# A change to a kernel

A Trainium2 kernel in raw Bass. Each change is traced through the code before it is run; then its result is given, and at the end why.

## The inputs

The reference program's inputs, by name, type and shape:

~~~text
x: float32 [32, 56, 128]
ctx_1024: float32 [32, 1500, 128]
mask_BxS2_bk0: bool [32, 1500]
L0_attn_in_proj_w: float32 [512, 128]
L0_attn_A_log: float32 [256, 16]
L0_attn_B_mat: float32 [256, 16]
L0_attn_C_mat: float32 [256, 16]
L0_attn_out_proj_w: float32 [128, 256]
L0_attn_ln_w: float32 [128]
L0_attn_ln_b: float32 [128]
L0_xattn_ln_x_g: float32 [128]
L0_xattn_ln_x_b: float32 [128]
L0_xattn_ln_l_g: float32 [128]
L0_xattn_ln_l_b: float32 [128]
L0_xattn_q_gamma: float32 [64]
L0_xattn_k_gamma: float32 [64]
L0_xattn_W_q: float32 [128, 128]
L0_xattn_W_kv: float32 [128, 256]
L0_xattn_W_out: float32 [128, 128]
L0_xattn_b_out: float32 [128]
L0_ffn_router_w: float32 [8, 128]
L0_ffn_w1: float32 [128, 1024]
L0_ffn_w2: float32 [1024, 128]
L1_attn_norm_scale: float32 [128]
L1_attn_in_proj_w: float32 [128, 512]
L1_attn_in_proj_b: float32 [512]
L1_attn_out_proj_w: float32 [256, 128]
L1_attn_out_proj_b: float32 [128]
L1_attn_dt_in_w: float32 [256, 64]
L1_attn_dt_in_b: float32 [64]
L1_attn_dt_out_w: float32 [64, 256]
L1_attn_dt_out_b: float32 [256]
L1_attn_b_proj_w: float32 [256, 16]
L1_attn_b_proj_b: float32 [16]
L1_attn_c_proj_w: float32 [256, 16]
L1_attn_c_proj_b: float32 [16]
L1_attn_conv_kernel: float32 [4, 256]
L1_attn_conv_bias: float32 [256]
L1_attn_a_log: float32 [256, 16]
L1_attn_d: float32 [256]
L1_attn_dt_bias: float32 [256]
L1_xattn_Wq: float32 [128, 128]
L1_xattn_bq: float32 [128]
L1_xattn_Wkv: float32 [128, 256]
L1_xattn_bkv: float32 [256]
L1_xattn_Wp: float32 [128, 128]
L1_xattn_bp: float32 [128]
L1_ffn_gate_weight: float32 [8, 128]
L1_ffn_e_score_correction_bias: float32 [8]
L1_ffn_gate_proj: float32 [8, 64, 128]
L1_ffn_up_proj: float32 [8, 64, 128]
L1_ffn_down_proj: float32 [8, 128, 64]
~~~

## The kernel

This version passes the check below. Parts that the changes do not touch are left out, as marked.

~~~python
from contextlib import ExitStack, contextmanager
from dataclasses import dataclass
import numpy as np
import concourse.bass as bass
from concourse import mybir
ALU = mybir.AluOpType
ACT = mybir.ActivationFunctionType
F32 = mybir.dt.float32
BF16 = mybir.dt.bfloat16
U8 = mybir.dt.uint8
AX = mybir.AxisListType.X
RMAX = bass.bass_isa.ReduceOp.max
P = 128
B, L, D = 32, 56, 128
T = B * L
T2 = 2 * L
NT = T // T2
NC = 4
CH = T // NC
BC = B // NC
TPC = NT // NC
# ... lines 22 to 24 left out
KP = 125
KT = S2 // KP
NX0 = 4
NX = 8
E = 8
NEG = -(2.0 ** 100)
LN_EPS = 1e-5
RMS_EPS = 1e-6
# ... lines 33 to 35 left out
        self.sem, self.base = sem, 0
# ... lines 37 to 47 left out
    def sb(self, name, shape, dt=F32):
        return self.ctx.enter_context(self.nc.sbuf_tensor(name, shape, dt))
    def kept_sem(self, name):
        return self.ctx.enter_context(self.nc.semaphore(name))
    def sem(self, name):
        if self.lent is None:
            return self.kept_sem(name)
        self.lent.append(self.nc.alloc_semaphore(name=name))
        return self.lent[-1]
# ... lines 57 to 63 left out
        def sb(name, shape, dt=F32):
            return ctx.enter_context(core.nc.sbuf_tensor(f"{stage}_{name}", shape, dt))
# ... lines 66 to 70 left out
    core.lent = []
# ... lines 72 to 75 left out
    core.lent = None
# ... lines 77 to 79 left out
def over(ap, shape):
    return ap.broadcast_to(shape)
def stage_constants(core):
    nc = core.nc
    core.ident = core.sb("ident", [P, P])
    core.ident2 = core.sb("ident2", [P, P])
    core.ones = core.sb("ones", [P, P])
    core.eps_ln = core.sb("eps_ln", [P, 1])
    core.eps_rms = core.sb("eps_rms", [P, 1])
    core.selector = core.sb("selector", [P, 32, P], BF16)
    core.x_tm = core.sb("x_tm", [T2, NT, D])
    core.xT = core.sb("xT", [D, T])
def expert_weights(core):
    core.up, core.down = core.sb("w_up", [D, E, P]), core.sb("w_down", [P, E, D])
    core.route0, core.route1 = core.sb("w_route0", [D, E]), core.sb("w_route1", [D, E])
    core.route_bias = core.sb("w_route_bias", [T2, E])
    core.prob = core.sb("w_prob", [T2, NT, E])
    core.loaded0, core.loaded1 = core.sem("w_loaded0"), core.sem("w_loaded1")
# ... lines 98 to 130 left out
    sb, _ = ctx.enter_context(scope(core, "mw"))
    core.mamba = MambaWeights(
        col=sb("col", [P, H2, 12]), alog=sb("alog", [P, H2, DS]), scale=sb("scale", [D, 1]), win=sb("win", [D, 2 * INNER]),
        wdt_in=sb("wdt_in", [P, H2, MAMBA_R]), wdt_out=sb("wdt_out", [MAMBA_R, INNER]), dtb=sb("dtb", [MAMBA_R, 1]),
        wbc=sb("wbc", [P, H2, P]), bcb=sb("bcb", [P, 1]), wout=sb("wout", [P, H2, D]), bout=sb("bout", [T2, D]),
        xnT=sb("xnT", [D, T]), loaded=core.kept_sem("mw_loaded"))
# ... lines 137 to 165 left out
    sb, _ = ctx.enter_context(scope(core, "cw"))
    core.causal = CausalWeights(
        wqkv=sb("wqkv", [D, 3, D]), bqk=sb("bqk", [D, 2]), cT=sb("cT", [D, T]), wp=sb("wp", [P, D]), bv2=sb("bv2", [P, 2]),
        bp=sb("bp", [T2, D]), loaded=core.sem("cw_loaded"))
# ... lines 170 to 175 left out
                     (w.bp[:, :], d["L1_xattn_bp"].partition_broadcast(T2))):
        sp.dma_start(dst, src).then_inc(w.loaded, 16)
def stage_norm(core, name, project=None, doubled=False, rms=False, gain=None, shift=None,
               residual=True, outT=None, beside=None, ready=None, second=False, router=None, narrow=False):
    nc = core.nc
    projected, stats, moments, scales, normed, turned = (
        core.shared(s) for s in ("n_proj", "n_stats", "n_moments", "n_scales", "n_normed", "n_turned"))
    squared, roots, offsets = (core.shared(s) for s in ("n_squared", "n_roots", "n_offsets"))
    kept, logits = core.shared("n_kept"), core.shared("n_logits")
# ... lines 185 to 191 stand in the diff
        mv = sb("mv", [T2, NT, 2])
        rstd = sb("rstd", [T2, R2, NT])
        std = sb("std", [T2, R2, NT])
        offset = sb("offset", [T2, NT]) if second else None
        next_eps = sb("next_eps", [T2, 1]) if second else None
        square = sb("square", [T2, NT])
        warm = sb("warm", [T2, 1])
        def value(n):
            return y[0:T2, n // TPC, (n % TPC) * D:(n % TPC + 1) * D] if project else core.x_tm[:, n, :]
        with nc.Block() as block:
            @block.tensor
            def _(pe):
                own = (core.ident2 if doubled else core.ident)[0:T2, 0:T2]
                if router is not None:
                    pe.wait_ge(core.loaded0, LOADED0)
                for c in range(NC + 3):
                    if beside and "ahead" in beside:
# ... lines 209 to 214 left out
                    if 2 <= c < NC + 2 and outT:
                        pe.wait_ge(normed.sem, normed(c - 1))
                        for r in range(TPC):
                            last = pe.transpose(xt[:, c - 2, r * T2:(r + 1) * T2], keep[:, (c - 2) * TPC + r, :],
                                                core.ident[0:T2, 0:T2])
                        last.then_inc(turned.sem, 1)
                    if c >= 3 and router is not None:
                        pe.wait_ge(kept.sem, kept(c - 2))
                        for r in range(TPC):
                            n = (c - 3) * TPC + r
                            last = pe.matmul(xt[0:T2, c - 3, CH + r * E:CH + (r + 1) * E], core.xT[:, n * T2:(n + 1) * T2],
                                             router[:, :], start=True, stop=True)
# ... lines 227 to 232 stand in the diff
                    tiles = slice(c * TPC, (c + 1) * TPC)
                    if project:
                        ve.wait_ge(projected.sem, projected(c + 1))
                    for n in range(c * TPC, (c + 1) * TPC):
                        last = ve.bn_stats(raw[:, n, :], value(n))
                    last.then_inc(stats.sem, 1)
                    ve.wait_ge(stats.sem, stats(c + 1))
                    for n in range(c * TPC, (c + 1) * TPC):
                        last = ve.bn_aggr(mv[:, n, :], raw[:, n, :])
                    last.then_inc(moments.sem, 1)
                    if rms:
                        ve.wait_ge(moments.sem, moments(c + 1))
                        ve.tensor_tensor(square[:, tiles], mv[:, tiles, 0], mv[:, tiles, 0], ALU.mult).then_inc(squared.sem, 1)
                        ve.wait_ge(squared.sem, squared(2 * c + 1))
                        ve.tensor_tensor(mv[:, tiles, 1], mv[:, tiles, 1], square[:, tiles], ALU.add).then_inc(squared.sem, 1)
                def normalise(c):
                    tiles = slice(c * TPC, (c + 1) * TPC)
                    ve.wait_ge(roots.sem, roots(c + 1))
                    ve.reciprocal(rstd[:, :, tiles], std[:, :, tiles]).then_inc(scales.sem, 1)
                    ve.wait_ge(scales.sem, scales(c + 1))
                    if second:
                        ve.scalar_tensor_tensor(offset[:, tiles], mv[:, tiles, 0], -1.0, rstd[:, 0, tiles], ALU.mult,
                                                ALU.mult).then_inc(offsets.sem, 1)
                    for n in range(c * TPC, (c + 1) * TPC):
                        if rms:
                            last = ve.tensor_scalar(keep[:, n, :], value(n), rstd[:, 0, n:n + 1], None, ALU.mult)
                        else:
                            last = ve.tensor_scalar(keep[:, n, :], value(n), mv[:, n, 0:1], rstd[:, R2 - 1, n:n + 1], ALU.subtract, ALU.mult)
                    last.then_inc(normed.sem, 1)
                if second:
                    ve.memset(next_eps[:, :], LN_EPS * LN_EPS).then_inc(offsets.sem, 1)
                if beside and "vector" in beside:
                    beside["vector"](ve, 0)
                for c in range(NC + 1):
                    if c < NC:
                        statistics(c)
                    if c:
# ... lines 270 to 275 stand in the diff
                act.activation(warm[:, :], eps[0:T2, :], ACT.Sqrt)
                if beside and "early" in beside:
                    beside["early"](act)
                for c in range(NC + 2):
                    if c < NC:
                        if rms:
                            act.wait_ge(squared.sem, squared(2 * c + 2))
                        else:
                            act.wait_ge(moments.sem, moments(c + 1))
                        if second:
                            if c == 0:
                                act.wait_ge(offsets.sem, offsets(1))
                            act.activation(std[:, 1, c * TPC:(c + 1) * TPC], mv[:, c * TPC:(c + 1) * TPC, 1], ACT.Sqrt,
                                           bias=next_eps[:, :], scale=1.0 + LN_EPS)
                        act.activation(std[:, 0, c * TPC:(c + 1) * TPC], mv[:, c * TPC:(c + 1) * TPC, 1], ACT.Sqrt,
                                       bias=eps[0:T2, :]).then_inc(roots.sem, 1)
                    if second and 1 <= c < NC + 1:
                        act.wait_ge(offsets.sem, offsets(c + 1))
                        act.wait_ge(normed.sem, normed(c))
                        for n in range((c - 1) * TPC, c * TPC):
                            act.activation(core.x_tm[:, n, :], value(n), ACT.Identity, bias=offset[:, n:n + 1],
                                           scale=rstd[:, 0, n:n + 1])
                    if c >= 2 and outT:
                        to, view = outT(c - 2)
# ... lines 300 to 313 stand in the diff
                        act.activation(warm[:, :], eps[0:T2, :], ACT.Sigmoid)
                if router is not None:
                    act.wait_ge(logits.sem, logits(NC))
                    act.activation(core.prob[:, :, :].rearrange("p (c r) e -> p c (r e)", c=NC), xt[0:T2, :, CH:CH + TPC * E], ACT.Sigmoid)
                if beside and "last" in beside:
                    beside["last"](act)
            if beside and "sync" in beside:
                @block.sync
                def _(sp):
                    beside["sync"](sp)
            if beside and "gpsimd" in beside:
                @block.gpsimd
                def _(pool):
                    beside["gpsimd"](pool)
# ... lines 328 to 343 left out
TC = 4
NCH = L // TC
RC = 3
# ... lines 347 to 350 left out
def stage_scan(core, gated_scope):
    nc, d = core.nc, core.dram
    sb, _ = gated_scope.enter_context(scope(core, "l0s"))
    gT = core.xT, sb("gT", [P, T])
    wout = sb("wout", [P, 2, D])
    with scope(core, "l0r") as (sb2, psum2):
# ... lines 357 to 367 left out
        shift = sb2("shift", [P, NCH])
# ... lines 369 to 378 left out
        py = psum2("py", [P, 512])
# ... lines 380 to 400 left out
        def load_x(eng, tiles, sem):
            for k in range(TC):
                src = d["x"].rearrange("b (j t) d -> t b j d", t=TC)[k]
                eng.dma_start(xr[k * B:(k + 1) * B, tiles, :], src[:, tiles, :]).then_inc(sem, 16)
        kept = [("x", p) for p in range(RC + 1)]
# ... lines 406 to 411 left out
        with nc.Block() as block:
# ... lines 413 to 422 left out
            def _(pool):
                pool.memset(core.ident[:, :], 0.0).then_inc(s["const"], 1)
# ... lines 425 to 442 left out
                pool.tensor_tensor(shift[:, REST], mv[:, REST, 0], rstd[:, REST], ALU.mult).then_inc(s["shift"], 1)
                pool.wait_ge(s["shift"], 1)
                pool.tensor_scalar(shift[:, REST], shift[:, REST], -1.0, None, ALU.mult).then_inc(s["shift"], 1)
# ... lines 446 to 458 left out
            def _(pe):
                def turn(p):
                    pe.wait_ge(s["normed"], p + 1)
                    if p:
                        pe.wait_ge(s["x_kept"], kept_at("x", p) - 1)
                    for r in range(2):
                        last = pe.transpose(pg[:, r * P:(r + 1) * P], xr[:, p if r == 0 else NCH - 1 - p, :], core.ident[:, :])
                    last.then_inc(s["xturned"], 1)
# ... lines 467 to 540 left out
            def _(act):
# ... lines 542 to 546 left out
                def root(k, tiles):
                    act.wait_ge(s["moments"], k + 1)
                    if k == 0:
                        act.wait_ge(s["const"], 2)
                    act.activation(rstd[:, tiles], mv[:, tiles, 1], ACT.Ln, bias=core.eps_ln[:, :]).then_inc(s["lnv"], 1)
                    act.wait_ge(s["lnv"], k + 1)
                    act.activation(rstd[:, tiles], rstd[:, tiles], ACT.Exp, scale=-0.5).then_inc(s["rstd"], 1)
# ... lines 554 to 558 left out
                def take_turned(p):
# ... lines 560 to 562 left out
                    act.activation(xnT[:, pair_of_chunks(p), :], pg[:, 0:2 * P].rearrange("p (r x) -> p r x", r=2), ACT.Identity,
                                   bias=lnw[:, 1:2], scale=lnw[:, 0:1]).then_inc(s["xT"], 1)
                def keep(what, p):
                    act.wait_ge(s["x_made"], kept_at(what, p))
                    act.activation((xs if what == "x" else gate)[:, :, pair_of_chunks(p), :],
                                   pg[:, :].rearrange("p (h r x) -> p h r x", h=2, r=2),
                                   ACT.Copy if what == "x" else ACT.Silu).then_inc(s["x_kept"], 1)
# ... lines 570 to 584 left out
                act.wait_ge(s["turned"], 2)
                act.activation(cA[:, 0, :], pu[:, NPU - 1, 0:NG], ACT.Copy, scale=0.5).then_inc(s["got"], 1)
# ... lines 587 to 598 left out
                for c in range(NCH):
                    if c < half_way:
                        act.wait_ge(s["y_made"], c + 1)
                        act.activation(yT[:, :, pair_of_chunks(c), :],
                                       py[:, :].rearrange("p (h r x) -> p h r x", h=2, r=2), ACT.Copy).then_inc(s["y_taken"], 1)
# ... lines 604 to 617 left out
            def _(ve):
# ... lines 619 to 628 left out
                def gated(c):
                    ve.wait_ge(s["y_made"], c + 1)
                    if c == half_way:
                        ve.wait_ge(s["x_kept"], len(kept))
                    for half in range(2):
                        of = slice(half * 2 * TC * B, (half + 1) * 2 * TC * B)
                        to = gT[half][:, :].rearrange("p (b c t) -> p c t b", t=TC, b=B)[:, pair_of_chunks(c)]
# ... lines 636 to 639 left out
                ve.tensor_reduce(spread[:, :], core.ident[:, :].rearrange("p (q c) -> p c q", q=P // RB), AX,
                                 ALU.add).then_inc(s["spread"], 1)
# ... lines 642 to 661 left out
                for c in range(NCH):
                    ve.wait_ge(s["filled"], c * FILLS + OWN)
                    for i in range(TC):
                        t = c * TC + i
                        for r in range(2):
                            if t:
                                ve.wait_ge(s["step"], scanned(t - 1) + r - 1)
                                prev = state(c, i - 1, r) if i else state(c - 1, TC - 1, r)
                                ve.scalar_tensor_tensor(state(c, i, r), prev, a_col[:, :], state(c, i, r), ALU.mult,
                                                        ALU.add).then_inc(s["step"], 1)
# ... lines 672 to 684 left out
HB, DH = 2, 64
QR = HB * L
QP = HB * DH
VW = DH + 1
HINV = 1.0 / D
LP = 64
def stage_attention(core, gated_projection, tail):
    nc, d = core.nc, core.dram
    with scope(core, "b") as (sb, psum):
        mk = sb("mk", [D, D])
        mv_ext = sb("mv_ext", [D, HB, VW])
        qw = sb("qw", [D, B, QR])
        latS = sb("latS", [L, B, HB, L])
        vl = sb("vl", [P, NT, HB, VW])
        wout, bout, att = tail.wout, tail.bout, tail.att
        negmask = sb("negmask", [P, KT, KP], BF16)
        onehot = sb("onehot", [P, B, QR], BF16)
        xc = sb("xc", [KP, NX0, KT, D])
        loads = [core.sem(f"b_load{x}") for x in range(NX)]
        stage_latents(core, gated_projection, mk, mv_ext, qw, latS, vl, wout, bout, negmask, onehot, xc, loads)
        with scope(core, "bl") as (sb3, psum3):
            stage_context(core, sb3, psum3, mk, mv_ext, qw, latS, vl, att, bout, negmask, onehot, xc, loads)
# ... lines 707 to 712 left out
def attention_tail(core, ctx):
    sb, _ = ctx.enter_context(scope(core, "bo"))
    return AttentionTail(aT=sb("aT", [HB * DH, T]), wout=sb("wout", [HB * DH, D]), bout=sb("bout", [T2, D]), att=sb("att", [P, B, DH]))
def context_in(core):
    return core.dram["ctx_1024"].rearrange("b (p k) f -> b p k f", k=KT)
def stage_latents(core, gated_projection, mk, mv_ext, qw, latS, vl, wout, bout, negmask, onehot, xc, ctx_loads):
    nc, d = core.nc, core.dram
    with scope(core, "bq") as (sb, psum):
        w = sb("w", [D, 3, D])
        lng = sb("lng", [D, 4])
# ... lines 723 to 729 stand in the diff
            sp.dma_start(w[:, 1:3, :], d["L0_xattn_W_kv"].rearrange("i (k o) -> i k o", k=2)).then_inc(loads, 16)
            for h in range(HB):
                for m, name in enumerate(("L0_xattn_q_gamma", "L0_xattn_k_gamma")):
                    sp.dma_start(gam[h * DH:(h + 1) * DH, m:m + 1], d[name].rearrange("(p a) -> p a", a=1)).then_inc(loads, 16)
            sp.dma_start(wout[:, :], d["L0_xattn_W_out"]).then_inc(loads, 16)
            sp.dma_start(bout[:, :], d["L0_xattn_b_out"].partition_broadcast(T2)).then_inc(loads, 16)
# ... lines 736 to 763 stand in the diff
            QB = 3
            def wide_out(c, h):
                return qw[:, c * BC:(c + 1) * BC, h * L:(h + 1) * L], ps[:, 6 + h, 0:CH].rearrange("p (b t) -> p b t", t=L)
            def lat_out(c, h):
                return (latS[:, c * BC:(c + 1) * BC, h, :],
                        ps[h * LP:h * LP + L, 0, 0:CH].rearrange("p (b t) -> p b t", t=L))
            with nc.Block() as block:
# ... lines 771 to 781 stand in the diff
                            if c:
                                pe.wait_ge(s[("keptq", "keptk")[which]], c)
                            for r in range(TPC):
                                last = pe.transpose(ps[:, 4 + which, r * P:(r + 1) * P],
                                                    qk[:, c * TPC + r, 2 * which:2 * which + 2, :].rearrange("p h d -> p (h d)"),
                                                    core.ident[:, :])
                            last.then_inc(s["turned"], 1)
                    def wide(c):
                        pe.wait_ge(s["keptq"], c + 1)
                        if c == 0:
                            pe.wait_ge(s["mktc"], 1)
                        for h in range(HB):
                            if c:
                                pe.wait_ge(widened[h], c)
                            rows = slice(h * DH, (h + 1) * DH)
                            pe.matmul(ps[:, 6 + h, 0:CH], mkT[rows, :], qT[rows, c * BC:(c + 1) * BC, 0:L], start=True,
                                      stop=True).then_inc(s["wide"], 1)
                    def latents(c):
                        pe.wait_ge(s["keptk"], c + 1)
                        if c:
                            for h in range(HB):
                                pe.wait_ge(latted[h], c)
                        for r in range(BC):
                            b = c * BC + r
                            for h in range(HB):
                                rows = slice(h * DH, (h + 1) * DH)
# ... lines 808 to 847 stand in the diff
                        act.activation(inv[:, of, :], ss[:, of, :], ACT.Sqrt, scale=1.0 / DH).then_inc(s["root"], 1)
                    def keep(c):
                        act.wait_ge(s["turned"], 2 * c + 2)
                        act.activation(kT[:, c * BC:(c + 1) * BC, :].rearrange("p b t -> p (b t)"), ps[:, 5, :],
                                       ACT.Copy).then_inc(s["keptk"], 1)
                    def evict(c):
                        act.wait_ge(s["wide"], 2 * c + 2)
                        act.activation(*wide_out(c, 1), ACT.Copy).then_inc(widened[1], 1)
                        act.wait_ge(s["lat"], c + 1)
# ... lines 857 to 906 stand in the diff
                        ve.reciprocal(inv[:, of, :], inv[:, of, :]).then_inc(s["inv"], 1)
                        ve.wait_ge(s["inv"], 2 * c + 2)
                        ve.tensor_tensor(qk[:, of, :, :], qk[:, of, :, :], over(inv[:, of, :].unsqueeze(3), [P, TPC, 4, DH]),
                                         ALU.mult).then_inc(s["unit"], 1)
                    def keep(c):
                        ve.wait_ge(s["turned"], 2 * c + 1)
                        ve.tensor_scalar(qT[:, c * BC:(c + 1) * BC, :].rearrange("p b t -> p (b t)"), ps[:, 4, :], gam[:, 0:1],
                                         None, ALU.mult).then_inc(s["keptq"], 1)
                    def evict(c):
                        ve.wait_ge(s["wide"], 2 * c + 1)
# ... lines 917 to 933 stand in the diff
    SUB = 3
    KS = KT // SUB
    KA = 2
    NX = len(ctx_loads)
    more = sb("more", [KP, NX - NX0, KT, D])
    stats = sb("stats", [KP, 2, KT, 6])
    total = sb("total", [KP, 2, KT])
    apart = sb("apart", [KP, 2, KT])
    within = sb("within", [KP, 2, KT])
    rstd = sb("rstd", [KP, 2, KT])
    shift = sb("shift", [KP, 2, KT])
    xcT = sb("xcT", [D, 2, KT * KP])
    sq = sb("sq", [KP, 2, KS, HB, DH])
    ss = sb("ss", [KP, 2, KT, HB])
    inv = sb("inv", [KP, 2, KT, HB])
    sc = sb("sc", [P, 3, KT + 1, QR])
# ... lines 950 to 973 left out
    with nc.Block() as block:
# ... lines 975 to 982 left out
        def _(pool):
# ... lines 984 to 995 left out
            def normalise(n):
# ... lines 997 to 1001 left out
                pool.tensor_tensor(shift[:, b, :], total[:, b, :], rstd[:, b, :], ALU.mult).then_inc(s["shift"], 1)
                pool.wait_ge(s["shift"], 2 * n + 1)
                pool.tensor_scalar(shift[:, b, :], shift[:, b, :], -0.5, 1.0, ALU.mult, ALU.add).then_inc(s["shift"], 1)
                pool.wait_ge(s["shift"], 2 * n + 2)
# ... lines 1006 to 1009 left out
            def moments(n):
                b = n % 2
                mean, sums = stats[:, b, :, 1::3], stats[:, b, :, 2::3]
                pool.wait_ge(s["stats"], n + 1)
                if n >= 2:
                    pool.wait_ge(s["shift"], 2 * n - 2)
                    pool.wait_ge(s["lnv"], n - 1)
                pool.tensor_tensor(apart[:, b, :], mean[:, :, 0], mean[:, :, 1], ALU.subtract).then_inc(s["spread"], 1)
                pool.tensor_tensor(total[:, b, :], mean[:, :, 0], mean[:, :, 1], ALU.add)
                pool.tensor_tensor(within[:, b, :], sums[:, :, 0], sums[:, :, 1], ALU.add).then_inc(s["spread"], 1)
# ... lines 1020 to 1024 left out
                pool.tensor_tensor(within[:, b, :], within[:, b, :], apart[:, b, :], ALU.add).then_inc(s["within"], 1)
# ... lines 1026 to 1028 left out
        def _(ve):
# ... lines 1030 to 1036 left out
            def scale(n):
                ve.wait_ge(s["inv"], n + 1)
# ... lines 1039 to 1042 left out
                for u in range(SUB):
                    tiles = slice(u * KS, (u + 1) * KS)
# ... lines 1045 to 1049 left out
            def weigh(n):
                ve.wait_ge(s["val"], n + 1)
                val = pO[:, val_at].rearrange("p (h v) -> p h v", v=VW)
                ve.reciprocal(rden[:, :], val[:, :, DH]).then_inc(s["rden"], 1)
# ... lines 1054 to 1065 left out
            def overall(n):
# ... lines 1067 to 1069 left out
                ve.tensor_reduce(peak[:, n % 2:n % 2 + 1], pM[0:QR, topT_at], AX, ALU.max).then_inc(s["peak"], 1)
# ... lines 1071 to 1078 left out
                ve.tensor_scalar(ss[:, n % 2, :, :], ss[:, n % 2, :, :], 1e-16 * DH, None, ALU.max).then_inc(s["floor"], 1)
            steps(((0, statistics), (4, overall), (3, scale), (6, weigh), (3, maximum), (2, lengths)))
        @block.scalar
        def _(act):
            load_tables(nc, act, LN_EXP_TABLES)
            def evict(n, u):
                act.wait_ge(s["turned"], n * SUB + u + 1)
                if n >= 2 and u == 0:
                    act.wait_ge(s["raw"], SUB * (n - 1))
                act.activation(xcT[:, n % 2, u * KS * KP:(u + 1) * KS * KP], pX[:, u, 0:KS * KP],
                               ACT.Copy).then_inc(s["xcT"], 1)
# ... lines 1090 to 1124 left out
            def diagonal(n):
# ... lines 1126 to 1128 left out
                act.activation(diag[:, n % 2, :], core.ident[0:QR, 0:QR], ACT.Identity,
                               scale=peak[:, n % 2:n % 2 + 1]).then_inc(s["diag"], 1)
# ... lines 1131 to 1135 left out
            def square(n, u):
                m = n * SUB + u
                act.wait_ge(s["keys"], m + 1)
                if m >= 2:
                    act.wait_ge(s["ss"], m - 1)
                act.activation(sq[:, m % 2, :, :, :], pX[0:KP, u, :].rearrange("p (k h d) -> p k h d", k=KS, h=HB),
                               ACT.Square).then_inc(s["sq"], 1)
# ... lines 1143 to 1147 left out
            def normalise(n):
                act.wait_ge(s["shift"], 2 * n + 2)
                for t in range(KT - KA, KT):
                    last = act.activation(context(n)[:, t, :], context(n)[:, t, :], ACT.Identity,
                                          bias=shift[:, n % 2, t:t + 1], scale=rstd[:, n % 2, t:t + 1])
                last.then_inc(s["xc_act"], 1)
            def roots(n):
# ... lines 1155 to 1158 left out
                act.activation(rstd[:, n % 2, :], within[:, n % 2, :], ACT.Ln, bias=core.eps_ln[0:KP, :],
                               scale=1.0 / D).then_inc(s["lnv"], 1)
# ... lines 1161 to 1165 left out
        def _(pe):
            def turn(n, u):
                m = n * SUB + u
                if u == 0:
                    pe.wait_ge(s["xc"], n + 1)
                    pe.wait_ge(s["xc_act"], n + 1)
                if n:
                    pe.wait_ge(s["sq"], m - SUB + 1)
                for r in range(KS):
                    last = pe.transpose(pX[:, u, r * KP:(r + 1) * KP], context(n)[:, u * KS + r, :],
                                        core.ident[0:KP, 0:KP])
                last.then_inc(s["turned"], 1)
# ... lines 1178 to 1281 left out
def stage_weighed(core, name, ph, products, openings, opened, mixes, project, expert):
# ... lines 1283 to 1286 left out
    def place(n, half, r):
        if n == 0 and half == 0:
            return r
        turn = n + half
        return EH + E * (turn - 1) + (2 * r + half if turn < NT else r)
    with scope(core, name) as (sb, psum):
# ... lines 1293 to 1297 left out
        total = sb("total", [T2, NT])
# ... lines 1299 to 1305 left out
        keep = sb("keep", [T2, NT, D])
# ... lines 1307 to 1311 left out
        with nc.Block() as block:
# ... lines 1313 to 1343 left out
            def _(act):
# ... lines 1345 to 1347 left out
                for c in range(NC + 2):
                    if c < NC:
                        tiles = slice(c * TPC, (c + 1) * TPC)
                        act.wait_ge(s["moments"], c + 1)
                        act.activation(std[:, 0, tiles], mv[:, tiles, 1], ACT.Sqrt, bias=core.eps_ln[0:T2, :])
                        act.activation(std[:, 1, tiles], mv[:, tiles, 1], ACT.Sqrt, bias=next_eps[:, :],
                                       scale=1.0 + RMS_EPS).then_inc(s["roots"], 1)
                    if 1 <= c < NC + 1:
                        act.wait_ge(s["scales"], 2 * c)
                        for n in range((c - 1) * TPC, c * TPC):
                            act.activation(core.x_tm[:, n, :], z[:, n, :], ACT.Identity,
                                           bias=offset[:, n:n + 1], scale=rstd[:, 0, n:n + 1])
# ... lines 1360 to 1363 left out
            def _(ve):
# ... lines 1365 to 1393 left out
                def scale_and_offset(c):
                    tiles = slice(c * TPC, (c + 1) * TPC)
# ... lines 1396 to 1411 left out
def stage_experts0(core, tail):
    nc, d = core.nc, core.dram
    NB = 4
    with scope(core, "f0") as (sb, psum):
# ... lines 1416 to 1419 left out
        def unit(n):
            c, e = n // E, n % E
            return c, e, hidden[:, e, c * CH:(c + 1) * CH]
        EARLY = E
        def product(pe, n):
            if n >= NB:
                pe.wait_ge(rects, n - NB + 1)
            pe.matmul(ph[:, n % NB, 0:CH], w1[:, n % E, :], core.xT[:, n // E * CH:(n // E + 1) * CH], start=True,
                      stop=True).then_inc(up, 1)
        def products(pe, c):
            for n in range(max(c * E, EARLY), (c + 1) * E):
                product(pe, n)
# ... lines 1432 to 1434 left out
        def square(act, n):
            act.wait_ge(rects, n + 1)
            act.activation(unit(n)[2], unit(n)[2], ACT.Square).then_inc(even, 1)
# ... lines 1438 to 1471 left out
        stage_norm(core, "bn", project=attention_projection, outT=by_batch(core.xT), router=core.route0, narrow=True,
                   beside={"ahead": turning["ahead"], "early": turning["early"], "vector": turning["vector"], "tensor": early_products,
# ... lines 1474 to 1495 left out
def stage_experts1(core):
# ... lines 1497 to 1502 left out
    with scope(core, "f1") as (sb, psum):
# ... lines 1504 to 1516 left out
        total = sb("total", [T2, NT])
        low = sb("low", [T2, NT, E], BF16)
        split = sb("split", [T2, NT, 96])
# ... lines 1520 to 1526 left out
        py = psum("py", [P, NC, 512])
# ... lines 1528 to 1531 left out
        def unit(n):
            c, e = n // PR, n % PR
            return c, e, hidden[:, e, c * CH:(c + 1) * CH]
        with nc.Block() as block:
            @block.sync
            def _(sp):
                rows = core.out.rearrange("b t d -> (b t) d").rearrange("(n p) d -> p n d", p=T2)
                for c in range(NC):
                    tiles = slice(c * TPC, (c + 1) * TPC)
# ... lines 1541 to 1590 left out
            def _(act):
# ... lines 1592 to 1601 left out
                for c in range(NC + 1):
                    if c < NC:
                        tiles = slice(c * TPC, (c + 1) * TPC)
# ... lines 1605 to 1651 left out
def stage_mamba(core, gated_scope):
# ... lines 1653 to 1656 left out
    with scope(core, "m") as (sb, psum):
# ... lines 1658 to 1689 left out
                    pool.tensor_scalar(bout[:, :], bout[:, :], 0.5, None, ALU.mult).then_inc(s["bias"], 1)
# ... lines 1691 to 1852 left out
                        ve.tensor_tensor(bc[rows, :], bc[rows, :], bc3[rows, :], ALU.subtract).then_inc(s["split"], 1)
# ... lines 1854 to 1863 left out
        NI, NS, NV, NB = 4, 7, 3, 4
# ... lines 1865 to 2048 left out
    turned, by_act, by_vector = (core.sem(f"bh_{x}") for x in ("turned", "by_act", "by_vector"))
# ... lines 2050 to 2052 left out
    def turn(pe, g):
        for r in range(GROUP):
            last = pe.transpose(ps[0:DH, g % 4, r * P:(r + 1) * P], att[:, g * GROUP + r, :], core.ident[:, :])
        last.then_inc(turned, 1)
# ... lines 2057 to 2070 left out
    def take(eng, copy, g, done):
        eng.wait_ge(turned, g + 1)
        for h in range(HB):
            dst = aT[h * DH:(h + 1) * DH, g * GROUP * L:(g + 1) * GROUP * L].rearrange("p (b t) -> p b t", t=L)
            src = ps[0:DH, g % 4, :].rearrange("p (b h t) -> p h b t", b=GROUP, h=HB)[:, h, :, 0:L]
            copy(dst, src).then_inc(done, 1)
# ... lines 2077 to 2091 left out
LP = 64
# ... lines 2093 to 2095 left out
def stage_causal(core, gated_projection):
    nc, d = core.nc, core.dram
    with scope(core, "c") as (sb, psum):
# ... lines 2099 to 2102 left out
        with scope(core, "cl") as (sb2, psum2):
# ... lines 2104 to 2117 left out
            VB = 8
            EARLY = 2
# ... lines 2120 to 2133 left out
                def products(pe, c, y, kept):
                    def keys(k):
                        if k == 0:
                            pe.wait_ge(w.loaded, CAUSAL_LOADED)
                        if k >= 2:
                            pe.wait_ge(ktaken, HR * (k - 1))
                        pe.matmul(kv[:, k % 2, 0:CH], wqkv[:, 1, :], cT[:, k * CH:(k + 1) * CH], start=True,
                                  stop=True).then_inc(kmade, 1)
                    def queries(k):
                        pe.wait_ge(kept.sem, kept(k + 1))
                        pe.matmul(y[:, k, 0:CH], wqkv[:, 0, :], core.xT[:, k * CH:(k + 1) * CH], start=True,
                                  stop=True).then_inc(qmade, 1)
                    if c < 2:
                        keys(c)
                    if c == 2:
                        for g in range(EARLY):
                            values_made(pe, g, kv[:, 2 + g, :])
                    if 3 <= c < NC + 3:
                        queries(c - 3)
                    if c in (3, 4):
                        keys(c - 1)
# ... lines 2155 to 2258 left out
                    def turn(n):
                        pe.wait_ge(s["probs"], n + 1)
                        for g in range(2):
                            if n:
                                pe.wait_ge(s["pT"], 2 * n - 1 + g)
                            for t in range(4):
                                x = g * 4 + t
                                last = pe.transpose(pT2[:, g, t * P:(t + 1) * P],
                                                    sc[:, n % 3, 2 * x:2 * x + 2, :].rearrange("p h t -> p (h t)"), core.ident[:, :])
                            last.then_inc(s["turned"], 1)
# ... lines 2269 to 2307 left out
                    def evict(n):
                        for g in range(2):
                            act.wait_ge(s["turned"], 2 * n + g + 1)
                            if n >= 2 and g == 0:
                                act.wait_ge(s["val"], n - 1)
                            act.activation(pT[:, n % 2, 4 * g:4 * g + 4, :].rearrange("p x q -> p (x q)"), pT2[:, g, :],
                                           ACT.Copy).then_inc(s["pT"], 1)
# ... lines 2315 to 2346 left out
                            ve.tensor_tensor(bp[:, :], bp[:, :], pO[0:T2, 1, bias_at], ALU.add).then_inc(s["bias"], 1)
# ... lines 2348 to 2354 left out
        core = Core(nc, dram, out, ctx)
# ... lines 2356 to 2415 left out
~~~

## The check

Each version is built for the chip and then run in the instruction-level simulator with its race detector on. The run must end, and the outputs must be finite and agree with the reference within bounds. A version can fail by a data race, a semaphore race, a deadlock, NaN or inf, wrong values, a read of memory that it has not written, or a refusal by the build. The simulator fills memory that was never written with NaN and refuses most reads of bytes that still belong to an earlier tile. The race detector takes semaphore waits and drains, with what follows from them, as order. Queue order serves between TensorE's matmuls and transposes, except in the row-tile case below; on another engine it does not order a compute instruction's write after an earlier compute instruction's read, whatever the distance. It also counts as data races, when nothing orders them, two engines on one PSUM bank and 32-partition quadrant, reads included; two matmuls from different row tiles of one tiling mode into one bank and quadrant; and two Pool instructions in which different Q7 cores both read or both write the same 16 partitions, the cores being counted from each operand's start partition. A wait on an engine's compute instruction covers its earlier compute instructions. Most reads of SBUF or PSUM bytes last written under another tensor's name are refused, padding included.

## Change 1, to the kernel above

~~~diff
--- before.py
+++ after.py
@@ -185,7 +185,7 @@
     with scope(core, name) as (sb, psum):
         y = psum("y", [P, NC, 512]) if project else None
         xt = y if narrow else psum("xt", [P, NC, 512]) if outT else None
-        follow = router is not None or narrow
+        follow = router is not None or narrow or (beside is not None and "products" in beside)
         keep = core.x_tm if residual and not second else sb("keep", [T2, NT, D])
         R2 = 2 if second else 1
         raw = sb("raw", [T2, NT, 6])
@@ -227,6 +227,8 @@
                         last.then_inc(logits.sem, 1)
                     if beside and "tensor" in beside:
                         beside["tensor"](pe, c, y, kept)
+                    if beside and "products" in beside:
+                        beside["products"](pe, c, y, xt, kept)
             @block.vector
             def _(ve):
                 def statistics(c):
@@ -270,6 +272,8 @@
                         normalise(c - 1)
                 if beside and "vector" in beside:
                     beside["vector"](ve, 1)
+                if beside and "takes" in beside:
+                    beside["takes"](ve, y, xt)
             @block.scalar
             def _(act):
                 eps = core.eps_rms if rms else core.eps_ln
@@ -300,14 +304,16 @@
                         if ready and c == 2:
                             act.wait_ge(*ready)
                         act.wait_ge(turned.sem, turned(c - 1))
+                        if gain is None:
+                            last = act.activation(to, view(xt[:, c - 2, 0:CH]), ACT.Copy)
+                        elif shift is None:
+                            last = act.activation(to, view(xt[:, c - 2, 0:CH]), ACT.Copy, scale=gain)
+                        else:
+                            last = act.activation(to, view(xt[:, c - 2, 0:CH]), ACT.Identity, bias=shift, scale=gain)
                         if follow:
-                            act.activation(to, view(xt[:, c - 2, 0:CH]), ACT.Copy).then_inc(kept.sem, 1)
-                        elif gain is None:
-                            act.activation(to, view(xt[:, c - 2, 0:CH]), ACT.Copy)
-                        elif shift is None:
-                            act.activation(to, view(xt[:, c - 2, 0:CH]), ACT.Copy, scale=gain)
-                        else:
-                            act.activation(to, view(xt[:, c - 2, 0:CH]), ACT.Identity, bias=shift, scale=gain)
+                            last.then_inc(kept.sem, 1)
+                    if beside and "copies" in beside:
+                        beside["copies"](act, c, y, xt)
                     if beside and "scalar" in beside:
                         beside["scalar"](act, c, y)
                     if c == NC - 1 and router is not None:
@@ -723,7 +729,15 @@
         gam = sb("gam", [P, 2])
         lT = sb("lT", [D, B, LP])
         mask8 = sb("mask8", [B, S2], U8)
+        gw = sb("gw", [D, 2, D])
+        bias = sb("bias", [D, D])
+        negmean = sb("negmean", [D, D])
+        qk = sb("qk", [P, NT, 4, DH])
+        sq = sb("sq", [P, 2, TPC, 4, DH])
+        floor = sb("floor", [P, 1])
         loads = core.sem("bq_loads")
+        first_qkv, first_qk, first_v, first_sq, filled = (core.sem(f"bq_{n}") for n in "qkv qk v sq filled".split())
+        FIRST = 2 * TPC
         def load(sp):
             sp.dma_start(lng[:, :], d["L0_xattn_ln"]).then_inc(loads, 16)
             sp.dma_start(w[:, 0, :], d["L0_xattn_W_q"]).then_inc(loads, 16)
@@ -736,28 +750,64 @@
             sp.dma_start(mask8[:, :], d["mask_BxS2_bk0"]).then_inc(loads, 16)
             for n in range(NX0):
                 sp.dma_start(xc[:, n, :, :], context_in(core)[n]).then_inc(ctx_loads[n], 16)
-        def zeros(pool):
-            pool.memset(lT[:, :, L:LP], 0.0)
+        ALL = 10 * 16
+        def square(pool, c, done):
+            tiles = qk[:, c * TPC:(c + 1) * TPC, :, :]
+            pool.tensor_tensor(sq[:, c % 2, :, :, :], tiles, tiles, ALU.mult).then_inc(done, 1)
+        def folds(pool):
+            pool.memset(lT[:, :, L:LP], 0.0).then_inc(filled, 1)
             pool.memset(negmask[:, :, :], 0.0)
-        ALL = 10 * 16
+            pool.memset(negmean[:, :], -HINV)
+            pool.memset(floor[:, :], 1e-8)
+            pool.memset(mv_ext[:, :, DH:VW], HINV)
+            pool.memset(vl[:, :, :, DH:VW], 1.0).then_inc(filled, 1)
+            pool.wait_ge(loads, ALL)
+            pool.tensor_scalar(gw[:, :, :], w[:, 1:3, :], lng[:, 0:1], None, ALU.mult)
+            pool.tensor_scalar(bias[:, :], core.ones[:, :], lng[:, 1:2], HINV, ALU.mult, ALU.mult)
+            pool.tensor_scalar(gam[:, 0:1], gam[:, 0:1], gam[:, 1:2], float(DH) ** -0.5, ALU.mult, ALU.mult)
+            pool.wait_ge(filled, 2)
+            pool.tensor_scalar(negmask[0:B, :, :], mask8[:, :].rearrange("b (p k) -> b k p", k=KT), -NEG, NEG, ALU.mult, ALU.add)
+            pool.wait_ge(first_qk, TPC)
+            square(pool, 0, first_sq)
+        def place(m, y, xt):
+            return (y[:, 0, :], y[:, 1, :], xt[:, 0, :], y[:, 2, :], xt[:, 1, :], y[:, 3, :], xt[:, 2, :])[m % 7]
+        def product(pe, m, out, done):
+            pe.matmul(out[:, 0:3 * D], lT[:, 2 * m:2 * m + 2, :], w[:, :, :], start=True, stop=True).then_inc(done, 1)
+        def first_products(pe, c, y, xt, kept):
+            if c == 3:
+                pe.wait_ge(filled, 1)
+                pe.wait_ge(loads, ALL)
+            for m in {3: (0, 1, 2), 4: (3, 4), 5: (5, 6), 6: (7,)}.get(c, ()):
+                pe.wait_ge(kept.sem, kept(min(c, 5) - 2))
+                if m == 7:
+                    pe.wait_ge(first_qk, 1)
+                    pe.wait_ge(first_v, 1)
+                product(pe, m, place(m, y, xt), first_qkv)
+        def first_lines(act):
+            act.activation(onehot[:, :, :], over(core.ident[:, 0:B].unsqueeze(2), [P, B, QR]), ACT.Copy)
+        def first_values(act, c, y, xt):
+            if c == 0:
+                act.wait_ge(filled, 2)
+            for m in range(FIRST if c == NC + 1 else 0):
+                act.wait_ge(first_qk, m + 1)
+                act.activation(vl[:, m, :, 0:DH], place(m, y, xt)[:, 2 * D:3 * D].rearrange("p (h d) -> p h d", d=DH),
+                               ACT.Copy).then_inc(first_v, 1)
+        def first_queries(ve, y, xt):
+            for m in range(FIRST):
+                ve.wait_ge(first_qkv, m + 1)
+                ve.tensor_copy(qk[:, m, :, :], place(m, y, xt)[:, 0:2 * D].rearrange("p (k d) -> p k d", d=DH)).then_inc(first_qk, 1)
         stage_norm(core, "l0p", project=gated_projection, second=True, gain=lng[:, 2:3], shift=lng[:, 3:4],
                    outT=lambda c: (lT[:, c * BC:(c + 1) * BC, 0:L], lambda ap: ap.rearrange("p (b t) -> p b t", t=L)),
-                   beside={"sync": load, "gpsimd": zeros}, ready=(loads, ALL))
+                   beside={"sync": load, "gpsimd": folds, "products": first_products, "early": first_lines,
+                           "copies": first_values, "takes": first_queries}, ready=(loads, ALL))
         with scope(core, "bw") as (sb2, psum2):
-            gw = sb2("gw", [D, 2, D])
-            bias = sb2("bias", [D, D])
-            negmean = sb2("negmean", [D, D])
             mkT = sb2("mkT", [P, D])
-            qk = sb2("qk", [P, NT, 4, DH])
-            sq = sb2("sq", [P, 2, TPC, 4, DH])
             ss = sb2("ss", [P, NT, 4])
             inv = sb2("inv", [P, NT, 4])
             qT = sb2("qT", [P, B, LP])
             kT = sb2("kT", [P, B, LP])
-            low = sb2("low", [B, 1])
-            floor = sb2("floor", [P, 1])
             ps = psum2("ps", [P, 8, 512])
-            names = "fold mean m mkt mktc qkv taken sq ss root inv unit turned keptq keptk wide lat widened latted gamma masked".split()
+            names = "mean m mkt mktc qkv taken sq ss root inv unit turned keptq keptk wide lat".split()
             s = {n: core.sem(f"bw_{n}") for n in names}
             widened = [core.sem(f"bw_widened{h}") for h in range(HB)]
             latted = [core.sem(f"bw_latted{h}") for h in range(HB)]
@@ -771,11 +821,10 @@
                 @block.tensor
                 def _(pe):
                     def products(c):
-                        for n in range(c * TPC, (c + 1) * TPC):
+                        for n in range(c * TPC - FIRST, (c + 1) * TPC - FIRST):
                             if n >= QB:
                                 pe.wait_ge(s["taken"], 2 * (n - QB + 1))
-                            pe.matmul(ps[:, 1 + n % QB, 0:3 * D], lT[:, 2 * n:2 * n + 2, :], w[:, :, :], start=True,
-                                      stop=True).then_inc(s["qkv"], 1)
+                            product(pe, FIRST + n, ps[:, 1 + n % QB, :], s["qkv"])
                     def turn(c):
                         pe.wait_ge(s["unit"], c + 1)
                         for which in range(2):
@@ -808,40 +857,35 @@
                                 last = pe.matmul(ps[h * LP:h * LP + L, 0, r * L:(r + 1) * L], kT[rows, b, 0:L], qT[rows, b, 0:L],
                                                  start=True, stop=True)
                         last.then_inc(s["lat"], 1)
-                    products(0)
-                    pe.wait_ge(s["fold"], 3)
+                    products(2)
                     out = ps[:, 0, 0:2 * D]
                     pe.matmul(out, negmean[:, :], gw[:, :, :], start=True, stop=False)
                     pe.matmul(out, bias[:, :], w[:, 1:3, :], start=False, stop=True).then_inc(s["mean"], 1)
-                    products(1)
-                    products(2)
+                    turn(0)
+                    products(3)
                     pe.wait_ge(s["m"], 2)
                     pe.transpose(ps[:, 0, 0:D], mk[:, :], core.ident[:, :]).then_inc(s["mkt"], 1)
-                    for c in range(NC + 1):
+                    for c in range(1, NC + 1):
                         if c < NC:
                             turn(c)
-                        if c == 0:
-                            products(NC - 1)
-                        if c:
-                            wide(c - 1)
-                            latents(c - 1)
+                        wide(c - 1)
+                        latents(c - 1)
                 @block.gpsimd
                 def _(pool):
-                    for c in range(NC):
-                        pool.wait_ge(s["taken"], 2 * (c + 1) * TPC)
-                        if c >= 2:
-                            pool.wait_ge(s["ss"], c - 1)
-                        tiles = qk[:, c * TPC:(c + 1) * TPC, :, :]
-                        pool.tensor_tensor(sq[:, c % 2, :, :, :], tiles, tiles, ALU.mult).then_inc(s["sq"], 1)
+                    square(pool, 1, s["sq"])
+                    for c in range(2, NC):
+                        pool.wait_ge(s["taken"], 2 * (c - 1) * TPC)
+                        pool.wait_ge(s["ss"], c - 1)
+                        square(pool, c, s["sq"])
                 @block.scalar
                 def _(act):
-                    def take(c):
-                        for n in range(c * TPC, (c + 1) * TPC):
-                            act.wait_ge(s["qkv"], n + 1)
-                            act.activation(qk[:, n, :, :], ps[:, 1 + n % QB, 0:2 * D].rearrange("p (k d) -> p k d", d=DH),
-                                           ACT.Copy).then_inc(s["taken"], 1)
-                            act.activation(vl[:, n, :, 0:DH], ps[:, 1 + n % QB, 2 * D:3 * D].rearrange("p (h d) -> p h d", d=DH),
-                                           ACT.Copy).then_inc(s["taken"], 1)
+                    def take(n):
+                        m = FIRST + n
+                        act.wait_ge(s["qkv"], n + 1)
+                        act.activation(qk[:, m, :, :], ps[:, 1 + n % QB, 0:2 * D].rearrange("p (k d) -> p k d", d=DH),
+                                       ACT.Copy).then_inc(s["taken"], 1)
+                        act.activation(vl[:, m, :, 0:DH], ps[:, 1 + n % QB, 2 * D:3 * D].rearrange("p (h d) -> p h d", d=DH),
+                                       ACT.Copy).then_inc(s["taken"], 1)
                     def root(c):
                         of = slice(c * TPC, (c + 1) * TPC)
                         act.wait_ge(s["ss"], c + 1)
@@ -857,50 +901,37 @@
                         act.activation(*lat_out(c, 1), ACT.Copy).then_inc(latted[1], 1)
                     take(0)
                     take(1)
-                    act.wait_ge(s["masked"], 1)
-                    act.activation(onehot[:, :, :], over(core.ident[:, 0:B].unsqueeze(2), [P, B, QR]), ACT.Copy)
                     root(0)
                     take(2)
+                    take(3)
+                    root(1)
+                    take(4)
+                    take(5)
+                    keep(0)
+                    take(6)
+                    take(7)
                     act.wait_ge(s["mkt"], 1)
                     act.activation(mkT[:, :], ps[:, 0, 0:D], ACT.Copy).then_inc(s["mktc"], 1)
-                    root(1)
-                    keep(0)
-                    take(3)
                     root(2)
                     keep(1)
                     evict(0)
                     root(3)
                     keep(2)
                     evict(1)
-                    act.activation(negmask[0:B, :, :], mask8[:, :].rearrange("b (p k) -> b k p", k=KT), ACT.Identity,
-                                   bias=low[:, :], scale=-NEG)
                     keep(3)
                     evict(2)
                     evict(3)
                 @block.vector
                 def _(ve):
-                    ve.memset(negmean[:, :], -HINV).then_inc(s["fold"], 1)
-                    ve.tensor_scalar(gw[:, :, :], w[:, 1:3, :], lng[:, 0:1], None, ALU.mult).then_inc(s["fold"], 1)
-                    ve.tensor_scalar(bias[:, :], core.ones[:, :], lng[:, 1:2], HINV, ALU.mult, ALU.mult).then_inc(s["fold"], 1)
-                    ve.memset(low[:, :], NEG).then_inc(s["masked"], 1)
-                    ve.memset(floor[:, :], 1e-8).then_inc(s["gamma"], 1)
-                    ve.memset(vl[:, :, :, DH:VW], 1.0)
-                    ve.memset(mv_ext[:, :, DH:VW], HINV)
-                    ve.tensor_scalar(gam[:, 0:1], gam[:, 0:1], gam[:, 1:2], float(DH) ** -0.5, ALU.mult,
-                                     ALU.mult).then_inc(s["gamma"], 1)
-                    ve.wait_ge(s["mean"], 1)
-                    ve.wait_ge(s["fold"], 3)
-                    ve.tensor_tensor(mk[:, :], gw[:, 0, :], ps[:, 0, 0:D], ALU.add).then_inc(s["m"], 1)
-                    ve.tensor_tensor(mv_ext[:, :, 0:DH], gw[:, 1, :].rearrange("p (h d) -> p h d", h=HB),
-                                     ps[:, 0, D:2 * D].rearrange("p (h d) -> p h d", h=HB), ALU.add).then_inc(s["m"], 1)
                     def total(c):
-                        ve.wait_ge(s["sq"], c + 1)
+                        if c:
+                            ve.wait_ge(s["sq"], c)
+                        else:
+                            ve.wait_ge(first_sq, 1)
                         ve.tensor_reduce(ss[:, c * TPC:(c + 1) * TPC, :], sq[:, c % 2, :, :, :], AX, ALU.add).then_inc(s["ss"], 1)
                     def unit(c):
                         of = slice(c * TPC, (c + 1) * TPC)
                         ve.wait_ge(s["root"], c + 1)
-                        if c == 0:
-                            ve.wait_ge(s["gamma"], 2)
                         ve.tensor_tensor(inv[:, of, :], inv[:, of, :], over(floor[:, :].unsqueeze(2), [P, TPC, 4]),
                                          ALU.max).then_inc(s["inv"], 1)
                         ve.wait_ge(s["inv"], 2 * c + 1)
@@ -917,17 +948,28 @@
                         ve.tensor_copy(*wide_out(c, 0)).then_inc(widened[0], 1)
                         ve.wait_ge(s["lat"], c + 1)
                         ve.tensor_copy(*lat_out(c, 0)).then_inc(latted[0], 1)
+                    def folded():
+                        ve.wait_ge(s["mean"], 1)
+                        ve.tensor_tensor(mk[:, :], gw[:, 0, :], ps[:, 0, 0:D], ALU.add).then_inc(s["m"], 1)
+                        ve.tensor_tensor(mv_ext[:, :, 0:DH], gw[:, 1, :].rearrange("p (h d) -> p h d", h=HB),
+                                         ps[:, 0, D:2 * D].rearrange("p (h d) -> p h d", h=HB), ALU.add).then_inc(s["m"], 1)
                     total(0)
                     total(1)
-                    for c in range(NC + 2):
-                        if c < NC:
-                            unit(c)
-                        if c + 2 < NC:
-                            total(c + 2)
-                        if 1 <= c < NC + 1:
-                            keep(c - 1)
-                        if c >= 2:
-                            evict(c - 2)
+                    unit(0)
+                    folded()
+                    unit(1)
+                    keep(0)
+                    total(2)
+                    keep(1)
+                    unit(2)
+                    total(3)
+                    evict(0)
+                    unit(3)
+                    keep(2)
+                    evict(1)
+                    keep(3)
+                    evict(2)
+                    evict(3)
 def stage_context(core, sb, psum, mk, mv_ext, qw, latS, vl, att, bout, negmask, onehot, xc, ctx_loads):
     nc = core.nc
     ctx_dram = context_in(core)
~~~

### Trace

1. Inventory.
- `follow` gains the test `"products" in beside`.
- The PE loop gets a `products` hook after transposes, the Vector block a `takes` hook at its end, and the scalar loop a `copies` hook.
- The scalar eviction of `xt` now picks gain and shift even when `follow` is set, and increments `kept` afterwards.
- `gw`, `bias`, `negmean`, `qk`, `sq`, `floor` move from "bw" to "bq". There are five new semaphores, and FIRST = 8.
- `zeros` becomes `folds` on Pool. `place`, `product`, `first_products`, `first_lines`, `first_values` and `first_queries` are new.
- "bw" loses `low` and six semaphore names. PE, Pool, scalar and Vector orders are rewritten so that only tiles 8..15 are produced there.

2. Constants: T2 = 112, NT = 16, NC = 4, TPC = 4, CH = 448, BC = 8. In "l0p" `y` has 4 banks and `xt` has 4, all eight. `place` gives m0 y0, m1 y1, m2 xt0, m3 y2, m4 xt1, m5 y3, m6 xt2, m7 y0. A product writes 384 fp32, inside one bank, on 128 partitions (2 × 64 columns of `lT`).

3. Is each bank free when its product is issued? At PE c=3 the wait is `kept(1)`, given by the scalar eviction at its c=2. Before that eviction the scalar queue has read y0 (c=1) and y1 (c=2), each after `normed`, so Vector has finished with both too. The eviction itself is the last read of xt0. At c=4, `kept(2)` follows the y2 reads and the xt1 eviction. At c=5, `kept(3)` follows the y3 reads at scalar c=4 and the xt2 eviction. xt3 is never reused. Bank by bank, the waits agree with the list in `place`.

4. Is m7 over m0 safe? It waits `first_qk` 1 and `first_v` 1, so both readers of y0 are done. Could Vector and scalar read one bank together? Scalar waits `first_qk` m+1, so Vector has left bank m before scalar enters, and Vector's next bank differs. Vector reads m7 in y0 only after `first_qkv` 8, which stands behind `first_v` 1. No PSUM conflict.

5. Operand data. m0..m3 read batches 0..7 (chunk 0, `kept(1)`), m4..m7 read batches 8..15 (chunk 1, `kept(2)`). The padding `lT[:, :, L:LP]` comes from Pool, and PE waits `filled` 1. `w` is covered by `loads` ALL = 160: lng, W_q, W_kv, four gammas, wout, bout and mask make ten DMAs. Each written and waited.

6. Can the norm block lock up? Scalar c=2 needs `turned(1)`, `normed(2)` and loads. PE has issued those transposes at c=2, and projections for later chunks stand at or before PE c=3 (lines left out). Scalar c=3 needs `turned(2)`, issued at PE c=3 before the hook. Scalar c=4 needs `turned(3)`, PE c=4. PE c=5 puts out its transposes, then waits `kept(3)`. Scalar c=5 evicts xt3, then waits on `first_qk`, which Vector feeds after its loop. PE c=6 exists since its range is NC+3, and needs only m0's copies. Pool's `first_qk` 4 needs m3, issued at PE c=4. There is no cycle.

7. `kept` accounting: `kept.sem` now rises by 4 in this norm. The lines that advance its base (328 to 343) are left out; `follow` is the printed name for that condition, but how the base moves cannot be seen. For other callers, those with `follow` formerly always got a plain Copy. A caller that passed a gain as well would now change; the printed "bn" call passes none, and the other calls are not shown.

8. Pool work. The negmask memset and the later write to `negmask[0:B]` are separated by `wait_ge(filled, 2)`. All operands start at partition 0, so cores coincide. `gw`, `bias` and `gam` follow the loads wait. Values: `mask * -NEG + NEG` gives NEG or 0 exactly, as the removed activation did. Nothing touches PSUM here, which the Trainium skill (PSUM page) forbids to Pool. Pool's `tensor_scalar` with a `[P,1]` pointer is new in the printed lines; the Trainium skill does not name a bar on it.
`square(pool, 0)` waits `first_qk` 4 for tiles 0..3. `vl` ones and values are disjoint columns.

9. `first_lines` reads `core.ident` and writes all of `onehot`, and the only wait removed with its old place, `masked`, guarded `low`, which no longer exists. The `fold` and `gamma` waits guarded buffers that Pool now finishes in the previous block. Does the block boundary order them? The passing version read `lT` in the "bw" block without waits on its writers there, so the order comes from the block exit itself.

10. "bw" PE: `products(2)` runs n=0..3, writing banks 1,2,3,1, with n=3 waiting `taken` 2. `lT` index is 8+n. Mean goes to bank 0. `turn(0)` waits `unit` 1. `products(3)` runs n=4..7 waiting taken 4,6,8,10. Scalar: take 0,1, root 0, take 2,3, root 1, take 4,5, keep 0, take 6,7. n=7 needs take(4), which precedes keep(0); keep(0) needs `turned` 2, already issued. Vector: total 0 (`first_sq` 1), total 1 (`sq` 1), unit 0, folded (`mean` 1 already issued). This flows.

11. Pool: square 1 unconditionally (tiles 4..7 from the previous block), square 2 at taken 8 and ss 1, square 3 at taken 16 and ss 2. `taken` 8 is n=0..3, which is tiles 8..11. The counts for `total(c)` with `sq` ≥ c are 1,2,3. sq slot 0 is rewritten only after total(0), slot 1 after total(1).

12. Later trips. Scalar mktc precedes root(2), which needs ss 3; Vector's total(2) comes after keep(0), free of PE's turn(1). PE turn(1) needs unit 2, keptq 1, keptk 1. Vector keep(1) needs turned 3, then unit(2) needs root 3, issued before scalar keep(1). PE turn(2) needs unit 3 and both keeps 2. total(3) gives ss 4, evict(0) needs wide 1 and lat 1, and scalar evict(0) precedes root(3), whose result unit(3) takes. wide(1) needs widened 1. turn(3) needs unit 4, keptq 3, keptk 3: Vector unit(3), keep(2) and scalar root(3), keep(2) stand before their evict(1). wide(2) needs evict(1), wide(3) needs evict(2). The chain ends.

13. Bank 0: mean is read by `folded`, then overwritten by the transpose after `m` 2, read by scalar, and overwritten by latents after `mktc` 1. Does unit(c) overwrite `qk` before Pool squares it? It waits `root`, hence `ss`, hence the square.

14. Space: the moved buffers are about 27 KB (`qk` 16384, `sq` 8192) beside the norm's `keep` of 8192. The "bw" block has the same tensors as before plus none, less `low`; during the norm `qT` and `kT` (16384) are absent. The overlap therefore stays near the old peak. Tensor and semaphore names coincide ("bq_sq"), as "bw_sq" did and built.

15. Weighing: no printed line yields a fault. The riskiest new access is the write of early products into `y` banks still used by the norm; `pe.wait_ge(kept.sem, kept(min(c, 5) - 2))` closes it, with `first_v` for m7. What remains open is the unseen base of `kept` and Pool's pointer `tensor_scalar`. The forecast is a pass.

Verdict before the run: it passes the check (chance of passing: 82 in 100).

### Result

The version passed the check. It also gave the right result on a Trainium2 chip.

## Why change 1 passed

A near version failed with a data race:

~~~text
RaceCondition: Single-core race (core 0)
WRITE(b_negmask) without proper synchronization with prior op WRITE(b_negmask) which is Pool instruction #54, but this WRITE is only synchronized with Pool instructions through #51.
Prior Instruction I-2740 :  PL Memset out=[dt.bfloat16@b_negmask_set:[[1500, 128], [1, 1500]]] mode=Const constant=0 
[cut]
~~~

From that version to this one:

~~~diff
--- before.py
+++ after.py
@@ -735,5 +735,4 @@
         qk = sb("qk", [P, NT, 4, DH])
         sq = sb("sq", [P, 2, TPC, 4, DH])
-        low = sb("low", [B, 1])
         floor = sb("floor", [P, 1])
         loads = core.sem("bq_loads")
@@ -758,5 +757,4 @@
         def folds(pool):
             pool.memset(lT[:, :, L:LP], 0.0).then_inc(filled, 1)
-            pool.memset(low[:, :], NEG)
             pool.memset(negmask[:, :, :], 0.0)
             pool.memset(negmean[:, :], -HINV)
@@ -768,4 +766,5 @@
             pool.tensor_scalar(bias[:, :], core.ones[:, :], lng[:, 1:2], HINV, ALU.mult, ALU.mult)
             pool.tensor_scalar(gam[:, 0:1], gam[:, 0:1], gam[:, 1:2], float(DH) ** -0.5, ALU.mult, ALU.mult)
+            pool.wait_ge(filled, 2)
             pool.tensor_scalar(negmask[0:B, :, :], mask8[:, :].rearrange("b (p k) -> b k p", k=KT), -NEG, NEG, ALU.mult, ALU.add)
             pool.wait_ge(first_qk, TPC)
~~~

The new Pool sequence could most easily have broken at `negmask`. `pool.memset(negmask[:, :, :], 0.0)` and the later `pool.tensor_scalar(negmask[0:B, :, :], mask8...` write the same bytes. `pool.wait_ge(loads, ALL)` does not order them, because only the DMAs raise `loads`.

`pool.wait_ge(filled, 2)` does. `filled` reaches 1 at the `lT` memset and 2 at the `vl` memset, which follows the `negmask` memset. By the check's stated rule, a wait on an engine's compute instruction covers its earlier compute instructions, so the `negmask` memset is complete.

The near version lacked that wait; its only other difference was a `low` tile with its memset, which this version drops and which does not touch `negmask`. Its message names a WRITE of `b_negmask` against Pool instruction #54, the memset of `b_negmask`, with order only through #51. The second write is not printed by name; it is likely the mask `tensor_scalar`. The rule comes from the message and the check: two Pool writes of the same bytes are not ordered by the queue. The GPSIMD page's warning that consecutive Pool instructions are no barrier points the same way, but its measured case is a read across cores. Whether the near version harms a chip: not run.

The PSUM reuse holds by `pe.wait_ge(kept.sem, kept(min(c, 5) - 2))`, with `first_qk` and `first_v` for m=7.

The trace in hindsight. Step 8 decided it: it names `wait_ge(filled, 2)` between the two `negmask` writes, though not that the second increment sits on the later `vl` memset. Step 15 ranked the PSUM reuse as riskier, and step 3 closes that.

Step 1 is false: it says "bw" loses "six semaphore names". The list falls from 21 to 16, so five go: `fold`, `widened`, `latted`, `gamma`, `masked`.

Step 6 (projections) and step 7 (the base of `kept`, other callers, the rest of the "bn" call) rested on left-out lines. The pass settles those and Pool's pointer `tensor_scalar`; the chip result was also right.

To carry over. When initialisation moves to Pool, look for a memset followed by a narrower Pool write of the same tensor in the same block, and check that a drain, or a wait on an increment of that memset or of a later Pool compute instruction, or a wait from which one of these follows through another engine, stands between them; here the wait on DMA loads does not order them.
